# A change to a kernel

A Trainium2 kernel in raw Bass. Each change is traced through the code before it is run; then its result is given, and at the end why.

## The inputs

From the reference program:

~~~python
kernel_name = 'mk_xattn_ffn_d1_seqx_r2_6bf6b0'
~~~

The reference program's inputs, by name, type and shape:

~~~text
x: float32 [32, 512, 512]
ctx_1024: float32 [32, 512, 512]
L0_ffn_W_exp: float32 [512, 2048]
L0_ffn_b_exp: float32 [2048]
L0_ffn_up_weights: float32 [11, 1024, 2, 2]
L0_ffn_up_bias: float32 [2048]
L0_ffn_down_weights: float32 [11, 1024, 2, 2]
L0_ffn_W_con: float32 [2048, 512]
L0_ffn_b_con: float32 [512]
L0_ffn_down_bias: float32 [512]
~~~

## The kernel

This version passes the check below. Parts that the changes do not touch are left out, as marked.

~~~python
import concourse.bass as bass
from concourse import mybir
from contextlib import ExitStack
def xattn_ffn_program(nc, x_in, ctx_in, w_exp, b_exp, up_w, up_bias, down_w, w_con, b_con, down_bias, out):
    f32 = mybir.dt.float32
    f32r = mybir.dt.float32r
    i32 = mybir.dt.int32
    ALU = mybir.AluOpType
    ACT = mybir.ActivationFunctionType
    P = 128
    B, S, D = x_in.shape
    H = w_exp.shape[1]
    KD = D // P
    KH = H // P
# ... lines 15 to 17 left out
    E = P // KH
    R = P // E
# ... lines 20 to 31 left out
    NX = 16
# ... lines 33 to 53 left out
    with es:
        def sb(name, shape, dt=f32, stack=es):
            return stack.enter_context(nc.sbuf_tensor(name, shape, dt))
        def sem(name):
            return es.enter_context(nc.semaphore(name))
# ... lines 59 to 64 left out
        LX = sb("LX", [P, 2, KH, P], stack=fold)
# ... lines 66 to 107 left out
        ident = sb("ident", [P, P])
        scr = sb("scr", [P, 8 * P])
        carry = sb("carry", [P, D // Q])
        keep = sb("keep", [P, T + 1], i32)
        st1 = sb("st1", [P, J, 6])
        mv1 = sb("mv1", [P, J, 2])
        ve1 = sb("ve1", [P, J])
        rstd1 = sb("rstd1", [P, J])
        st2 = sb("st2", [P, J, 6])
        mv2 = sb("mv2", [P, J, 2])
        ve2 = sb("ve2", [P, J])
        rstd2 = sb("rstd2", [P, J])
        neg_half = sb("neg_half", [P, J])
        wait_pad = sb("wait_pad", [P, J + 1])
        eps = sb("eps", [P, J])
        gelu_bias = sb("gelu_bias", [P, KH])
        hc_up = scr[:, 0:HIGH * PAIRS * 4].rearrange("p (s m e) -> p s m e", s=HIGH, m=PAIRS)
        same_e = scr[:, 128:128 + E]
        bias_rows = scr[0:2 * KH, 256:256 + P]
        bcol = scr[:, 384:384 + 2 * KH]
        yb = scr[:, 448:448 + KH]
        ybt = scr[:, 512:512 + 4 * PAIRS].rearrange("p (e m) -> p e m", e=4)
        high_half = scr[:, 640:640 + R * KH // 2]
        high_full = scr[:, 768:768 + R * KH]
        bias_tmp = kvT[:, :, :].rearrange("p b i -> p (b i)")
        gelu_even = scr[:, 576:576 + KH]
        rank_matrix = scr[:, 768:768 + P]
        def rank_major(a):
            return a.rearrange("p (e r) -> p r e", e=E)
        def flat(a):
            return a.rearrange("p a b -> p (a b)")
        low_src = [flat(Z[:, 0:8, :]), flat(wcon[:, 8:16, :])]
        low_parts = [csrc_a[:, :], csrc_b[:, :]]
        low_rows = [a.rearrange("k (s n) -> k s n", s=2)
                    for a in (Z[0:KH, 8, 0:4 * P], flat(LX[:, 1, 0:4, :])[0:KH])]
        low_lanes = [flat(a)[0:KH, 0:6 * P].rearrange("k (n m) -> k n m", m=P)
                     for a in (Z[:, 14:16, :], wcon[:, 0:2, :])]
        top_src = [flat(Z[:, 10:12, :]), flat(WT[:, 8:10, :])]
        top_parts = [parts_up[:, :], csrc_a[:, 8 * P:16 * P]]
        top_choice = flat(HX[:, 0, 0:8, :]).rearrange("p (o b m) -> p o b m", o=4, b=2)
        part_choice = flat(HX[:, 0, 8:12, :]).rearrange("p (s b m) -> p s b m", s=2, b=2)
        high_src = [flat(HX[:, 1, 0:8, :]), flat(HX[:, 1, 8:16, :])]
# ... lines 150 to 161 stand in the diff
        ctx_loaded = [sem("ctxa_loaded"), sem("ctxb_loaded")]
        out_stored = sem("out_stored")
        last_stored = sem("last_stored")
        ident_zero = sem("ident_zero")
        ident_ready = sem("ident_ready")
        sel_zero = sem("sel_zero")
        sel_ready = sem("sel_ready")
        const_ready = sem("const_ready")
        const_base = sem("const_base")
        neg_ready = sem("neg_ready")
        mask_ready = sem("mask_ready")
        sel_rounded = sem("sel_rounded")
        parts_zeroed = [sem("parts_up_zeroed"), sem("parts_dn_zeroed")]
        coef_hi = sem("coef_hi")
        coef_lo = sem("coef_lo")
        coef_spread = sem("coef_spread")
        path_product = sem("path_product")
        low_matrix_ready = sem("low_matrix_ready")
        high_matrix_ready = sem("high_matrix_ready")
        bcol_turned = sem("bcol_turned")
        bcol_kept = sem("bcol_kept")
        bias_low = sem("bias_low")
        yb_kept = sem("yb_kept")
        yb_step = sem("yb_step")
        gelu_even_ready = sem("gelu_even_ready")
        rank_matrix_ready = sem("rank_matrix_ready")
        gelu_ranked = sem("gelu_ranked")
        gelu_bias_ready = sem("gelu_bias_ready")
        fold_made = sem("fold_made")
        fold_kept = {"act": sem("fold_kept_act"), "dve": sem("fold_kept_dve")}
        hi_split = sem("hi_split")
        neg_ident_ready = sem("neg_ident_ready")
        hi_taken = sem("hi_taken")
        bias_row_ready = sem("bias_row_ready")
        high_loaded = [sem("high_up_loaded"), sem("high_dn_loaded")]
        HIGH_LOADS = KH - 1
        wsum_ready = sem("wsum_ready")
        top_spread = sem("top_spread")
        top_zeroed = sem("top_zeroed")
        top_sel_ready = sem("top_sel_ready")
        sel_padded = sem("sel_padded")
        lanes_ready = sem("lanes_ready")
# ... lines 204 to 289 left out
        PLAIN = range(len(WHOLE), PARTED[0])
        def low_part(dn, stage, lane):
            rows, off, n = src_place(stage)
            return low_parts[dn][lane:lane + rows, off:off + n].rearrange("q (b x) -> q b x", b=2)
        def low_whole(dn, stage):
            rows, off, n = src_place(stage)
            return low_src[dn][0:rows, off:off + n].rearrange("q (x b) -> q b x", b=2)
        def parts_zero(dn):
            first, last = src_place(PARTED[0])[1], sum(src_place(PARTED[-1])[1:])
            return low_parts[dn][:, first:last].bitcast(f32)
        def spreads(dn, stage):
            return dn * (LOWS + HIGH) + stage + 1
        SPREAD_ORDER = (list(range(LOWS + HIGH)), [*range(PARTED[0]), *range(LOWS, LOWS + HIGH), *PARTED])
        def spread_count(dn, stage):
            return dn * (LOWS + HIGH) + SPREAD_ORDER[dn].index(stage) + 1
        UP_DONE = LOWS + HIGH
        ALL_DONE = 2 * UP_DONE
        def path_stage(eng, cur, prev, coef, stage):
            lanes, outer = coef.shape[0], coef.shape[1]
            return eng.tensor_tensor(out=cur.rearrange("p (o a l) -> p o a l", o=outer, a=2),
                                     in0=prev.rearrange("p (o l) -> p o l", o=outer).unsqueeze(2)
                                     .to_broadcast([lanes, outer, 2, 1 << stage]), in1=coef, op=ALU.mult)
        def top_part(dn, lane):
            return top_parts[dn][lane:lane + 4].rearrange("q (b x) -> q b x", b=2)
        def top_whole(dn):
            return top_src[dn][0:4].rearrange("q (x b) -> q b x", b=2)
        TOP_PLACE = ((4, 0, 1, 2), (0, 1, 2, 3))
        TOPS = len(TOP_PLACE[0])
        TOP_FREED = (None, PARTED[0] - 1, PARTED[0], LOWS - 1)
        def w1_columns(w, r):
            return w[:, :, :, r * E:(r + 1) * E].rearrange("p k c e -> p c k e")
        Zd = Z[:, :, :].rearrange("p a b -> p (a b)").rearrange("p (c h) -> p c h", c=KD)
        def kept(kind, i, bank):
            whole = bank[:, :]
            if kind == "WT":
                return WT[:, i, :], whole
            if kind == "low_up":
                return low_folded[:, i, :], whole
            if kind == "high_up":
                return w1_columns(W1f, i), whole.rearrange("p (c k e) -> p c k e", c=KD, e=E)
            if kind == "turn_high":
                return HX[:, 1, 4 * i:4 * i + 4, :].rearrange("p a b -> p (a b)"), whole
            if kind == "high_dn":
# ... lines 333 to 339 stand in the diff
            assert kind == "back"
            return wcon[:, i, :], whole
        def w2_slot(i):
            slot = W2_USE[i][0]
            if slot in W2_W1F:
                return w2s[:, W2_W1F[slot]:W2_W1F[slot] + 2, :]
            if slot in W2_DIRECT:
                par, kk = W2_DIRECT[slot]
                return w2r[:, par, kk, :, :]
            if slot == W2_APART:
                return w2s[:, 1:NP + 2:NP, :]
            return w2x[:, W2_NEXT_X[slot], :, :]
        def w2_space_free(eng, i):
            slot, use = W2_USE[i]
            if use:
                eng.wait_ge(w2_stored[slot], use * NX)
            elif slot in W2_W1F:
                eng.wait_ge(w1_lo, NG * (W2_W1F[slot] % NP + 1))
            elif slot == W2_APART:
                eng.wait_ge(w1_lo, NG)
            elif slot == 5:
                eng.wait_ge(w1_lo, NG * (NP - 1))
            elif slot == 12:
                eng.wait_ge(w1_lo, NG * NP)
        def wait_w2_stored(eng, k):
            slot, use = W2_USE[W2_ORDER.index(k)]
            eng.wait_ge(w2_stored[slot], (use + 1) * NX)
        def w1_stage(n, g):
            m0, m1 = GROUPS[g]
            if n % 2:
                return w1r[:, m0:m1, :, :]
            pos, first = ((6, 0), (6, 2), (4, 0))[g]
            return xop[:, pos, :, :, :].rearrange("p v c n -> p (v c n)").rearrange("p (m a n) -> p m a n", m=4, a=2)\
                [:, first:first + m1 - m0, :, :]
        def w1_store_of(n, g):
            return w1_stored[n % 2][g], n // 2
        def w1_group(n, g):
            p = W1_ORDER[n]
            if g == 0:
                return W1f[:, p, :, :].rearrange("p (m c) n -> p m (c n)", m=2)
            if g == 1:
                return W1f[:, p + NP, 2:4, :].rearrange("p (m c) n -> p m (c n)", m=1)
            return stmp[:, n % 2, :, :]
# ... lines 383 to 403 left out
        def load_high(eng, weights, dn):
            for b in range(HIGH):
                rows, off, n = src_place(b)
                top = KH >> (b + 1)
                src = weights[LOW + b].rearrange("(i l e n) x y -> i e l (n x y)", i=top, e=E, n=R)
                dst = high_src[dn][0:rows, off:off + n].rearrange("q (l n) -> q l n", l=1 << b)
                for i in range(top):
                    eng.dma_start(dst[i * E:(i + 1) * E], src[i]).then_inc(high_loaded[dn], NX)
# ... lines 412 to 423 left out
        def _(sp):
# ... lines 425 to 442 left out
            up_src = up_dram.rearrange("k (e r) d -> (k e) (r d)", e=E)
# ... lines 444 to 448 left out
            wcon_src = w_con.rearrange("(k e r) d -> (k e) (r d)", e=E, r=R)
# ... lines 450 to 556 left out
            end = U - 1
            for j in range(J):
                store_last_row(sp, j, (0, 1))
            sp.wait_ge(out_stored, end * (2 * G * NX) + J * G * NX)
            sp.wait_ge(last_stored, G * NX)
        @block.gpsimd
        def _(pool):
            nc.gpsimd.memset(ident[:, :], 0.0).then_inc(ident_zero, 1)
            pool.wait_ge(ident_zero, 1)
            nc.gpsimd.affine_select(out=ident[:, :], in_=ident[:, :], compare_op=ALU.not_equal, fill=1.0, base=0,
                                    pattern=[[-1, P]], channel_multiplier=1).then_inc(ident_ready, 1)
            pool.wait_ge(sel_zero, 1)
            def choose(a, stage):
                rows = (P // 2) >> stage
                for bit in range(2):
                    v = a[0:rows, bit, :].rearrange("q (a b) -> q a b", b=1 << stage)
                    nc.gpsimd.affine_select(out=v, in_=v, compare_op=ALU.not_equal, fill=1.0, base=bit,
                                            pattern=[[-1, P >> stage], [0, 1 << stage]], channel_multiplier=2)\
                        .then_inc(sel_ready, 1)
            def choose_high(b):
                top = KH >> (b + 1)
                for bit in range(2):
                    v = sel[0:E * top, b, bit, :].rearrange("q (i t l e) -> q i t l e", t=2, l=1 << b, e=E)[:, :, bit]
                    nc.gpsimd.affine_select(out=v, in_=v, compare_op=ALU.not_equal, fill=1.0, base=0,
                                            pattern=[[-E, top], [0, 1 << b], [-1, E]], channel_multiplier=1)\
                        .then_inc(sel_ready, 1)
            nc.gpsimd.memset(sel_parts[:, :, :, :].bitcast(f32), 0.0).then_inc(sel_padded, 1)
            nc.gpsimd.memset(top_sel[:, :, :, :].bitcast(f32), 0.0).then_inc(sel_padded, 1)
            pool.wait_ge(sel_zero, 2)
            for stage in reversed(PARTED):
                choose(part_choice[:, stage - PARTED[0]], stage)
            v = top_choice[0:Q].rearrange("q o b (h m) -> q o b h m", h=2)
            for bit in range(2):
                nc.gpsimd.affine_select(out=v[:, :, bit, bit, :], in_=v[:, :, bit, bit, :], compare_op=ALU.not_equal,
                                        fill=1.0, base=0, pattern=[[-1, 4], [0, P // 2]], channel_multiplier=1)\
                    .then_inc(top_sel_ready, 1)
            for stage in reversed(PLAIN):
                choose(sel[:, HIGH + stage - PLAIN[0]], stage)
            load_coefs(pool, down_w, 1)
            nc.gpsimd.memset(parts_zero(1), 0.0).then_inc(parts_zeroed[1], 1)
            load_high(pool, down_w, 1)
            for b in range(HIGH):
# ... lines 599 to 605 stand in the diff
            nc.gpsimd.memset(top_parts[1].bitcast(f32), 0.0).then_inc(top_zeroed, 1)
            def high_matrix(dn):
                pool.wait_ge(path_product, ALL_DONE if dn else UP_DONE)
                pool.wait_ge(mask_ready, 1)
                if dn:
                    pool.wait_ge(coef_spread, ALL_DONE)
                nc.gpsimd.tensor_tensor(
                    out=HX[:, dn, :, :].rearrange("p r (k e) -> p r k e", e=E),
                    in0=high_full.rearrange("p (r k) -> p r k", r=R).unsqueeze(3).to_broadcast([P, R, KH, E]),
                    in1=same_e.unsqueeze(1).unsqueeze(1).to_broadcast([P, R, KH, E]), op=ALU.mult)\
                    .then_inc(high_matrix_ready, 1)
            def rstd_rows(t):
                pool.wait_ge(mean1_ready, t * J + J)
                nc.gpsimd.tensor_tensor(out=ve1[:, :], in0=mv1[:, :, 1], in1=eps[:, :], op=ALU.add).then_inc(eps1_added, 1)
                pool.wait_ge(eps1_added, t + 1)
                nc.gpsimd.tensor_tensor(out=rstd1[:, :], in0=ve1[:, :], in1=neg_half[:, :], op=ALU.pow)\
                    .then_inc(rstd1_ready, 1)
            def rstd_gated(t, js=range(J)):
                for j in js:
                    pool.wait_ge(mean2_ready, t * J + (j + 1))
                    nc.gpsimd.tensor_tensor(out=ve2[:, j:j + 1], in0=mv2[:, j, 1:2], in1=eps[:, j:j + 1], op=ALU.add)\
                        .then_inc(eps2_added, 1)
                    pool.wait_ge(eps2_added, t * J + (j + 1))
                    nc.gpsimd.tensor_tensor(out=rstd2[:, j:j + 1], in0=ve2[:, j:j + 1], in1=neg_half[:, j:j + 1],
                                            op=ALU.pow).then_inc(rstd2_ready, 1)
            def add_bias(t, h, x, js=range(J)):
                for j in js:
                    pool.wait_ge(xn_ready, t * J + (j + 1))
                    nc.gpsimd.tensor_tensor(out=x[:, J * h + j, :], in0=x[:, J * h + j, :], in1=bias_row[:, :],
                                            op=ALU.add).then_inc(bias_added, 1)
            def weight_sums(n):
                p = W1_ORDER[n]
                a11, a12 = w1_group(n, 0)[:, 0, :], w1_group(n, 0)[:, 1, :]
                a21 = W1f[:, p + NP, 0:2, :].rearrange("p c n -> p (c n)")
                a22 = w1_group(n, 1)[:, 0, :]
                s2, s1, s3, s4 = (stmp[:, n % 2, i, :] for i in range(4))
                wait(pool, w1_lo, (n - 1) * NG)
                nc.gpsimd.tensor_tensor(out=s1, in0=a21, in1=a22, op=ALU.add).then_inc(wsum_ready, 1)
                pool.wait_ge(wsum_ready, 4 * n + 1)
                nc.gpsimd.tensor_tensor(out=s2, in0=s1, in1=a11, op=ALU.subtract).then_inc(wsum_ready, 1)
                nc.gpsimd.tensor_tensor(out=s3, in0=a11, in1=a21, op=ALU.subtract).then_inc(wsum_ready, 1)
                pool.wait_ge(wsum_ready, 4 * n + 3)
# ... lines 648 to 663 left out
            weight_sums(5)
            rstd_gated(1, (3,))
            weight_sums(6)
            weight_sums(7)
            pool.wait_ge(bias_row_ready, 1)
            add_bias(1, 1, xs[0], (0, 1))
            add_bias(1, 1, xs[0], (2, 3))
            pool.wait_ge(coef_loaded, NX)
            pool.wait_ge(yb_kept, 1)
            n = 0
            def step(ins):
                nonlocal n
                n += 1
                ins.then_inc(yb_step, 1)
            for bit in range(HIGH):
                v = yb.rearrange("p (h s l) -> p h s l", s=2, l=1 << bit)
                c = hc_up[:, bit, :, :].rearrange("p (h l) e -> p h l e", l=1 << bit)
                tt = ybt.rearrange("p e (h l) -> p e h l", l=1 << bit)
                if n:
                    pool.wait_ge(yb_step, n)
                for e in range(4):
                    step(nc.gpsimd.tensor_tensor(out=tt[:, e], in0=v[:, :, e % 2, :], in1=c[:, :, :, e], op=ALU.mult))
                pool.wait_ge(yb_step, n)
                for o in range(2):
                    step(nc.gpsimd.tensor_tensor(out=v[:, :, o, :], in0=tt[:, 2 * o], in1=tt[:, 2 * o + 1], op=ALU.add))
            pool.wait_ge(yb_step, n)
            nc.gpsimd.tensor_tensor(out=gelu_even, in0=yb, in1=bcol[:, KH:2 * KH], op=ALU.add)\
                .then_inc(gelu_even_ready, 1)
            pool.wait_ge(m_done, NM)
            add_bias(0, 0, xs[0])
            def body(u, x):
                for h in range(2):
                    rstd_rows(u * 2 + h)
                    rstd_gated(u * 2 + h)
                    add_bias(u * 2 + h, h, x)
            for u in range(1, U):
                body(u, xs[u % 2])
            end = U - 1
            pool.wait_ge(ya_out, U * J)
            for g in range(G):
                pool.dma_start(out_rows[g, end * 2], xs[end % 2][Q * g:Q * g + Q, 0:J, :]).then_inc(last_stored, NX)
        @block.scalar
# ... lines 706 to 713 stand in the diff
                if kind == "low_dn":
                    act.wait_ge(fold_made, n + 1)
                    w2_space_free(act, i)
                    act.activation(w2_slot(i)[:, 0, :], bank[:, :], ACT.Copy).then_inc(hi_split, 1)
                    if i % 2:
                        act.wait_ge(hi_taken, i // 2 + 1)
                        act.activation(w2_slot(i - 1)[:, 1, :], ps_f[(n - 1) % 3][:, :], ACT.Copy)\
                           .then_inc(fold_kept["act"], 1)
                elif FOLD[n][2] == "act":
                    act.wait_ge(fold_made, n + 1)
                    act.activation(*kept(kind, i, bank), ACT.Copy).then_inc(fold_kept["act"], 1)
            def square(u, h):
                act.wait_ge(ctx_loaded[h], (u + 1) * (G * NX))
                act.activation(ctx_rows_of(h), ctx_rows_of(h), ACT.Square).then_inc(squared, 1)
            def coefs_hi(dn, stage):
                act.wait_ge(low_loaded[dn], LOW_LOADS * NX)
                act.wait_ge(parts_zeroed[dn], 1)
# ... lines 731 to 737 stand in the diff
                for g in groups:
                    if g == 2:
                        act.wait_ge(wsum_ready, 4 * n + 4)
                    stored, count = w1_store_of(n, g)
                    wait(act, stored, count * NX)
                    act.activation(w1_stage(n, g)[:, :, 0, :], w1_group(n, g), ACT.Copy).then_inc(w1_hi, 1)
            def tokens_hi(u, m, first):
                if not first:
                    act.wait_ge(m_done, u * PER + (m + 1 - NM))
                if m in (0, 1):
                    if first:
                        wait_kept(act, "tokens", J - 1)
                    else:
                        act.wait_ge(xT_moved[0], moved_by(u))
                elif m == 5:
                    if first:
                        wait_kept(act, "tokens", 2 * J - 1)
                    else:
                        act.wait_ge(xT_moved[1], moved_by(u))
                else:
                    act.wait_ge(xsum_ready, u * 4 + {3: 1, 4: 2, 2: 3, 6: 4}[m])
                act.activation(xop[:, XPOS[m], 0, :, :], x_source(m), ACT.Copy).then_inc(xhi_ready, 1)
            def top_hi(dn):
                act.wait_ge(top_loaded[dn], NX)
                act.wait_ge(top_zeroed, dn + 1)
                act.activation(top_part(dn, 0), top_whole(dn), ACT.Copy).then_inc(coef_hi, 1)
            act.wait_ge(ident_ready, 1)
            act.activation(scr[:, 1016:1024], ident[:, 0:8], ACT.Gelu)
            for k in range(KH):
                if k == KH // 2:
                    for stage in PARTED:
                        coefs_hi(0, stage)
                    top_hi(0)
                    act.dma_start(bias_row[:, :], b_con.partition_broadcast(P)).then_inc(bias_loaded, NX)
                    act.dma_start(bias_tmp, down_bias.partition_broadcast(P)).then_inc(bias_loaded, NX)
                    for stage in PARTED:
                        coefs_hi(1, stage)
                fold_step("WT", k)
            for k in range(KH):
# ... lines 777 to 782 stand in the diff
            act.wait_ge(path_product, UP_DONE)
            act.wait_ge(mask_ready, 1)
            for e in range(E):
                last = act.activation(HX[:, 0, :, :].rearrange("p r (k e) -> p r k e", e=E)[:, :, :, e],
                                      high_full.rearrange("p (r k) -> p r k", r=R), ACT.Copy, scale=same_e[:, e:e + 1])
            last.then_inc(high_matrix_ready, 1)
            for r in range(R):
                fold_step("high_up", r)
                if r == 6:
# ... lines 792 to 806 stand in the diff
            weights_hi(1)
            for r in range(3, 8):
                fold_step("high_dn", r)
            weights_hi(2)
            for r in range(8, 12):
                fold_step("high_dn", r)
            weights_hi(3)
            fold_step("high_dn", 12)
            for i in range(2):
                fold_step("tokens", i)
            for r in range(13, R):
                fold_step("high_dn", r)
            for i in range(2, J):
                fold_step("tokens", i)
            weights_hi(4)
            for q in range(KH // 4):
                fold_step("turn_low", q)
            for k in range(4):
                fold_step("back", k)
            weights_hi(5)
            for k in range(4, 10):
                fold_step("back", k)
            for i in range(J, J + 2):
                fold_step("tokens", i)
            weights_hi(6)
            for k in range(10, KH):
                fold_step("back", k)
            for i in range(J + 2, 2 * J):
                fold_step("tokens", i)
            tokens_hi(0, 0, True)
            for k in range(2):
                fold_step("low_dn", k)
            tokens_hi(0, 1, True)
            for k in range(2, 4):
                fold_step("low_dn", k)
            weights_hi(7)
            for k in range(4, 6):
                fold_step("low_dn", k)
            tokens_hi(0, 3, True)
            for k in range(6, 8):
                fold_step("low_dn", k)
            tokens_hi(0, 5, True)
            for k in range(8, W2_BEHIND):
# ... lines 850 to 852 left out
            def body(u, par, first, last):
                def copy(p, i, bank, m):
                    act.wait_ge(m_done, u * PER + (p * NM + m + 1))
                    act.activation(st[:, i, :], bank[:, :], ACT.Copy).then_inc(copied, 1)
# ... lines 857 to 866 left out
                def round_g(p, q, n):
# ... lines 868 to 870 left out
                    act.activation(ghi[:, p % 2, q, :], g32[:, q, :], ACT.Copy).then_inc(ghi_ready, 1)
                for p in range(NP):
# ... lines 873 to 887 left out
                    if first and p == 0:
# ... lines 889 to 897 left out
                        act.activation(gelu_bias[:, :], ps_yb[:, 0:KH], ACT.Copy).then_inc(gelu_bias_ready, 1)
# ... lines 899 to 938 left out
        def _(dve):
# ... lines 940 to 950 left out
            nc.vector.reduce_sum(same_e, ident[:, :].rearrange("p (k e) -> p e k", e=E), axis=mybir.AxisListType.X)\
# ... lines 952 to 959 left out
            def path_products(dn, first, stages, places, full, spare, outer):
                prev = None
                for stage in range(stages):
# ... lines 963 to 966 left out
                    if prev is None:
                        last = nc.vector.tensor_copy(cur.rearrange("p (o a l) -> p o a l", o=outer, a=2),
                                                     spread_view(ps[bank][:, col:col + n], first, stage, outer))
                    else:
                        dve.wait_ge(path_product, spreads(dn, first + stage - 1))
                        banks = max(1, n // 512)
                        m = n // banks
                        for c in range(banks):
                            coef = spread_view(ps[bank + c][:, col:col + m], first, stage, outer // banks)
                            last = path_stage(nc.vector, cur[:, c * m:(c + 1) * m],
                                              prev[:, c * m // 2:(c + 1) * m // 2], coef, stage)
                    last.then_inc(path_product, 1)
# ... lines 979 to 998 left out
            def low_products(dn):
                if dn:
                    dve.wait_ge(low_matrix_ready, 1)
                path_products(dn, 0, LOWS, LOW_PLACE, half[:, :], flat(LX[:, dn, :, :]), KH)
            def top_products(dn):
                dve.wait_ge(path_product, spreads(dn, LOWS - 1))
                for c, bank in enumerate(TOP_PLACE[dn]):
                    dve.wait_ge(top_spread, dn * TOPS + c + 1)
                    whole, paths = LX[:, dn, 4 * c:4 * c + 4, :], half[:, 2 * c * P:2 * (c + 1) * P]
                    coef = spread_view(ps[bank][:, :], 0, LOW - 1, KH // 4)
                    if dn:
                        last = nc.vector.tensor_tensor(
                            out=whole.rearrange("p o (r a e) -> p o a e r", r=R, a=2),
                            in0=paths.rearrange("p (o e r) -> p o e r", o=KH // 4, r=R).unsqueeze(2)
                            .to_broadcast([P, KH // 4, 2, E // 2, R]),
                            in1=coef.rearrange("p o a (e r) -> p o a e r", r=R), op=ALU.mult)
                    else:
                        last = path_stage(nc.vector, flat(whole), paths, coef, LOW - 1)
# ... lines 1017 to 1362 left out
                nc.vector.tensor_tensor(out=x_end[:, J + j, :], in0=end_bank[j][:, :], in1=x_end[:, J + j, :], op=ALU.add)\
                    .then_inc(yb_out, 1)
            low_part_end(2)
            add_b(end, NP - 2, x_end, J - 1)
            low_part_end(3)
            for j in range(J):
                finish_end(j)
            for j in range(J):
                add_b_end(j)
        @block.tensor
        def _(pe):
            pe.wait_ge(ident_ready, 1)
            def spread(dn):
                def stage_spread(src, place, stage, choice, order):
                    rows, off, n = src_place(stage)
                    bank, col = place
                    v = src[0:rows, off:off + n].rearrange(order, o=KH, a=2, b=2)
                    for bit in range(2):
                        last = nc.tensor.matmul(ps[bank][:, col:col + n // 2], sel[0:rows, choice, bit, :],
                                                v[:, :, :, :, bit], start=(bit == 0), stop=(bit == 1))
                    last.then_inc(coef_spread, 1)
                def whole_spread(place, stage):
                    bank, col = place
                    n = 2 << stage
                    for i in range(n):
                        at = col + i * KH
                        last = nc.tensor.matmul(ps[bank][:, at:at + KH], low_lanes[dn][:, n - 2 + i, :], ident[0:KH, 0:KH],
                                                start=True, stop=True)
                    last.then_inc(coef_spread, 1)
                def parted_spread(place, stage):
                    rows, off, n = src_place(stage)
                    bank = place[0]
                    for c in range(n // 1024):
                        for bit in range(2):
                            at = off + bit * (n // 2) + c * 512
                            last = nc.tensor.matmul(ps[bank + c][:, :], sel_parts[:, stage - PARTED[0], bit, :],
                                                    low_parts[dn][:, at:at + 512],
                                                    start=(bit == 0), stop=(bit == 1))
                    last.then_inc(coef_spread, 1)
                def top(cs):
                    pe.wait_ge(top_sel_ready, 4)
                    pe.wait_ge(coef_lo, dn * PARTS + PARTS)
# ... lines 1405 to 1410 stand in the diff
                            last = nc.tensor.matmul(ps[TOP_PLACE[dn][c]][:, :], top_sel[:, c, bit, :],
                                                    top_parts[dn][:, bit * 512:(bit + 1) * 512],
                                                    start=(bit == 0), stop=(bit == 1))
                        last.then_inc(top_spread, 1)
                def low(stages):
                    pe.wait_ge(low_loaded[dn], LOW_LOADS * NX)
                    for stage in stages:
                        if dn:
                            pe.wait_ge(path_product, max(stage, 3) + 1)
                        if stage in WHOLE:
                            pe.wait_ge(lanes_ready, 3 * dn + 2 * stage + 1)
                            whole_spread(LOW_PLACE[stage], stage)
                        elif stage in PARTED:
                            i = stage - PARTED[0]
                            pe.wait_ge(sel_rounded, 2)
                            pe.wait_ge(coef_lo, dn * PARTS + i + 1)
                            parted_spread(LOW_PLACE[stage], stage)
                        else:
                            pe.wait_ge(sel_ready, 2 * (LOWS - stage))
                            stage_spread(low_src[dn], LOW_PLACE[stage], stage, HIGH + stage - PLAIN[0], "q (o l a b) -> q o a l b")
                def high(stages):
                    pe.wait_ge(high_loaded[dn], HIGH_LOADS * NX)
                    pe.wait_ge(sel_ready, 2 * (len(PARTED) + len(PLAIN) + HIGH))
                    if dn:
                        pe.wait_ge(path_product, UP_DONE)
                    for b in stages:
                        stage_spread(high_src[dn], HIGH_PLACE[b], b, b, "q (l o a b) -> q o a l b")
                return low, high, top
            def fold_step(kind, i):
                n = fold_at(kind, i)
                bank = ps_f[n % 3]
                if n >= 3:
                    who, count = kept_count[n - 3]
                    pe.wait_ge(fold_kept[who], count)
                if kind == "low_up":
                    nc.tensor.matmul(bank[:, :], LX[:, 0, i, :], WT[:, i, :], start=True, stop=True)\
                        .then_inc(fold_made, 1)
                    return
                if kind == "low_dn":
                    k = W2_ORDER[i]
                    wait_kept(pe, "back", k)
                    nc.tensor.matmul(bank[:, :], LX[:, 1, k, :], wcon[:, k, :], start=True, stop=True)\
                        .then_inc(fold_made, 1)
                    if i % 2:
                        pe.wait_ge(neg_ident_ready, 1)
                        pe.wait_ge(hi_split, i)
                        nc.tensor.matmul(ps_f[(n - 1) % 3][:, :], neg_ident[:, :], w2_slot(i - 1)[:, 0, :],
                                         start=False, stop=True, skip_group_check=True).then_inc(hi_taken, 1)
                    return
                if kind == "tokens":
                    pe.wait_ge(xn_ready, i + 1)
                for c in range(4):
                    o = bank[:, c * P:(c + 1) * P]
                    block_c = slice(c * P, (c + 1) * P)
                    if kind == "WT":
                        last = nc.tensor.transpose(o, wexp[:, c, i * P:(i + 1) * P], ident[:, :])
                    elif kind == "high_up":
                        last = nc.tensor.matmul(o, Z[:, i, block_c], HX[:, 0, i, :], start=True, stop=True)
                    elif kind == "turn_high":
                        last = nc.tensor.transpose(o, HX[:, 1, 4 * i + c, :], ident[:, :])
# ... lines 1471 to 1477 stand in the diff
                        last = nc.tensor.transpose(o, Zd[:, c, i * P:(i + 1) * P], ident[:, :])
                last.then_inc(fold_made, 1)
            spread_low, spread_high, spread_top = spread(0)
            spread_low_dn, spread_high_dn, spread_top_dn = spread(1)
            for k in range(KH):
                if k == KH // 2:
                    spread_low(range(LOWS))
                if k % 4 == 0:
                    pe.wait_ge(wexp_loaded[k // 4], NX)
                if k == 3 * KH // 4:
                    spread_top((0, 1))
                if k == 3 * KH // 4 + 2:
                    spread_top((2,))
                fold_step("WT", k)
            spread_top((3,))
            pe.wait_ge(low_matrix_ready, 1)
# ... lines 1494 to 1499 stand in the diff
            pe.wait_ge(high_matrix_ready, 1)
            for r in range(R):
                if r % 4 == 0:
                    pe.wait_ge(z_loaded[r // 4], NX)
                fold_step("high_up", r)
                if r == 3:
# ... lines 1506 to 1523 stand in the diff
                wait_kept(pe, "turn_high", r // 4)
                fold_step("high_dn", r)
                if r == R - 4:
                    for i in range(2):
                        fold_step("tokens", i)
            for i in range(2, J):
                fold_step("tokens", i)
# ... lines 1531 to 1537 stand in the diff
                if k == 10:
                    for i in range(J, J + 2):
                        fold_step("tokens", i)
                fold_step("back", k)
            for i in range(J + 2, 2 * J):
                fold_step("tokens", i)
            wait_kept(pe, "turn_low", KH // 4 - 1)
            def product(u, p, m, first):
                n = p * NM + m
                slot = n % RING
                if p == 0:
                    pe.wait_ge(xlo_ready, u * NM + (XPOS[m] + 1))
                if first and n < NM:
                    pe.wait_ge(w1_lo, NG * (NP - 1) + [m0 <= m < m1 for m0, m1 in GROUPS].index(True) + 1)
                else:
                    pe.wait_ge(w1_loaded[slot], u * (PER // RING * NX) + (n // RING + (slot == RING - 1)) * NX)
                if m == 0 and not (first and p == 0):
                    pe.wait_ge(gelu_ready, u * (NP * 4) + (p * 4 - 1))
                if m == 2:
                    pe.wait_ge(copied, u * (NP * 3) + (p * 3 + 1))
                if m == 3 and not (first and p == 0):
                    pe.wait_ge(h_ready, u * (NP * 3) + p * 3)
                if m == 4:
                    pe.wait_ge(copied, u * (NP * 3) + (p * 3 + 2))
                if m == 5:
                    pe.wait_ge(copied, u * (NP * 3) + (p * 3 + 3))
                if m == 6:
                    pe.wait_ge(h_ready, u * (NP * 3) + (p * 3 + 2))
                bank = (ps_b, ps_a, ps_b, ps_c, ps_b, ps_c, ps_b)[m]
                opens = m in (0, 1, 3)
                terms = [(w, v, c) for c in range(2) for w, v in ((0, 0), (0, 1), (1, 0))]
                for i, (w, v, c) in enumerate(terms):
                    last = nc.tensor.matmul(bank[:, :], w1r[:, slot, w, c * P:(c + 1) * P], xop[:, XPOS[m], v, c, :],
                                            start=(opens and i == 0), stop=(i == len(terms) - 1), skip_group_check=True)
                last.then_inc(m_done, 1)
            terms_of = ((ghi, 0), (ghi, 1), (glo, 0))
            def down_a(u, p, part, first):
                kk, js = part // 2, (0, 1) if part % 2 == 0 else (2, 3)
                q = (0, 3)[kk]
                if first and p == 0 and part == 0:
                    wait_kept(pe, "low_dn", KH - 2)
                    wait_kept(pe, "low_dn", KH - 1)
                if part == 0:
# ... lines 1581 to 1685 left out
~~~

## The check

Each version is built for the chip and then run in the instruction-level simulator with its race detector on. The run must end, and the outputs must be finite and agree with the reference within bounds. A version can fail by a data race, a semaphore race, a deadlock, NaN or inf, wrong values, a read of memory that it has not written, or a refusal by the build. The simulator fills memory that was never written with NaN and refuses most reads of bytes that still belong to an earlier tile.

## Change 1, to the kernel above

~~~diff
--- before.py
+++ after.py
@@ -150,12 +150,14 @@
         ps = [es.enter_context(nc.psum_tensor(f"ps{i}", [P, 512], f32)) for i in range(8)]
         ps_a, ps_b, ps_c, ps_yb = ps[0:4]
         ps_ya = ps[4:8]
+        bias_turned = ps[0][:, 512 - 2 * KH:512]
         end_bank = (ps_yb, ps_a, ps_c, ps_b)
         ps_f = ps[5:8]
         low_loaded = [sem("low_up_loaded"), sem("low_dn_loaded")]
         top_loaded = [sem("top_up_loaded"), sem("top_dn_loaded")]
         coef_loaded = sem("coef_loaded")
         bias_loaded = sem("bias_loaded")
+        bias_rows_loaded = sem("bias_rows_loaded")
         wexp_loaded = [sem(f"wexp_loaded{c}") for c in range(4)]
         wcon_loaded = [sem("wcon_low_loaded"), sem("wcon_high_loaded")]
         x_loaded = [sem("xa_loaded"), sem("xb_loaded")]
@@ -333,7 +335,8 @@
                 return Zd[:, :, :].rearrange("p c (k r e) -> p c k r e", k=KH, r=R)[:, :, :, i, :],\
                     whole.rearrange("p (c k e) -> p c k e", c=KD, e=E)
             if kind == "turn_low":
-                return LX[:, 1, 4 * i:4 * i + 4, :].rearrange("p a b -> p (a b)"), whole
+                return LX[:, 1, 4 * i:4 * i + 4, :].rearrange("p a (r e) -> p a r e", e=E),\
+                    whole.rearrange("p (a e r) -> p a r e", a=4, e=E)
             if kind == "tokens":
                 return raw[:, i // J, :, :].rearrange("p c (g j i) -> p c g j i", g=G, j=J)[:, :, :, i % J, :],\
                     whole.rearrange("p (c g i) -> p c g i", c=KD, g=G)
@@ -599,7 +602,7 @@
                 choose_high(b)
             nc.gpsimd.memset(neg_half[:, :], -0.5).then_inc(neg_ready, 1)
             nc.gpsimd.memset(eps[:, :], EPS).then_inc(neg_ready, 1)
-            pool.wait_ge(bias_loaded, 4 * NX)
+            pool.wait_ge(bias_loaded, 2 * NX)
             nc.gpsimd.tensor_tensor(out=bias_row[:, :], in0=bias_row[:, :], in1=bias_tmp, op=ALU.add)\
                 .then_inc(bias_row_ready, 1)
             pool.wait_ge(fold_made, fold_at("low_up", KH - 1) + 1)
@@ -706,8 +709,8 @@
         def _(act):
             load_coefs(act, up_w, 0)
             load_top(act, up_w, 0)
-            act.dma_start(bias_rows[0:KH, :], b_exp.rearrange("(k p) -> k p", p=P)).then_inc(bias_loaded, NX)
-            act.dma_start(bias_rows[KH:2 * KH, :], up_bias.rearrange("(k p) -> k p", p=P)).then_inc(bias_loaded, NX)
+            act.dma_start(bias_rows[0:KH, :], b_exp.rearrange("(k p) -> k p", p=P)).then_inc(bias_rows_loaded, NX)
+            act.dma_start(bias_rows[KH:2 * KH, :], up_bias.rearrange("(k p) -> k p", p=P)).then_inc(bias_rows_loaded, NX)
             def fold_step(kind, i):
                 n = fold_at(kind, i)
                 bank = ps_f[n % 3]
@@ -731,7 +734,6 @@
                 act.activation(low_part(dn, stage, 0), low_whole(dn, stage), ACT.Copy).then_inc(coef_hi, 1)
             def weights_hi(n, groups=range(NG)):
                 if n == 0:
-                    act.wait_ge(bias_low, 1)
                     wait_kept(act, "high_up", R - 1)
                 if n == 1:
                     act.wait_ge(top_spread, 2 * TOPS)
@@ -777,6 +779,11 @@
                 fold_step("low_up", k)
                 if k == 1:
                     square(0, 0)
+                if k == 3:
+                    act.wait_ge(bcol_turned, 1)
+                    act.activation(bcol, bias_turned, ACT.Copy).then_inc(bcol_kept, 1)
+            act.wait_ge(bias_low, 1)
+            act.activation(yb, bias_turned[:, 0:KH], ACT.Copy).then_inc(yb_kept, 1)
             top_hi(1)
             act.dma_start(hc_up, up_w[LOW:LOW + HIGH].rearrange("s (m p) a b -> p s m (a b)", p=P))\
                .then_inc(coef_loaded, NX)
@@ -792,15 +799,11 @@
                     square(0, 1)
                     act.wait_ge(coef_spread, ALL_DONE)
                     act.activation(neg_ident[:, :], ident[:, :], ACT.Copy, scale=-1.0).then_inc(neg_ident_ready, 1)
-                if r == 13:
-                    act.wait_ge(bcol_turned, 1)
-                    act.activation(bcol, ps[4][:, 256:256 + 2 * KH], ACT.Copy).then_inc(bcol_kept, 1)
             for q in range(R // 4):
                 fold_step("turn_high", q)
             weights_hi(0)
             for r in range(3):
                 fold_step("high_dn", r)
-            act.activation(yb, ps[4][:, 256:256 + KH], ACT.Copy).then_inc(yb_kept, 1)
             act.wait_ge(high_matrix_ready, 2)
             act.activation(rank_matrix.rearrange("p (r e) -> p r e", e=E), rank_major(ident[:, :]), ACT.Copy)\
                .then_inc(rank_matrix_ready, 1)
@@ -1405,6 +1408,7 @@
                     for c in cs:
                         if dn:
                             pe.wait_ge(path_product, spreads(dn, LOWS - 1))
+                            pe.wait_ge(yb_kept, 1)
                         elif TOP_FREED[c] is not None:
                             pe.wait_ge(path_product, spreads(dn, TOP_FREED[c]))
                         for bit in range(2):
@@ -1471,7 +1475,7 @@
                     elif kind == "high_dn":
                         last = nc.tensor.matmul(o, wcon[:, i, block_c], HX[:, 1, i, :], start=True, stop=True)
                     elif kind == "turn_low":
-                        last = nc.tensor.matmul(o, LX[:, 1, 4 * i + c, :], rank_major(ident[:, :]), start=True, stop=True)
+                        last = nc.tensor.transpose(o, LX[:, 1, 4 * i + c, :], ident[:, :])
                     elif kind == "tokens":
                         last = nc.tensor.transpose(o, kv[:, i % J, block_c], ident[:, :])
                     elif kind == "back":
@@ -1494,6 +1498,16 @@
             for k in range(KH):
                 wait_kept(pe, "WT", k)
                 fold_step("low_up", k)
+                if k == 0:
+                    pe.wait_ge(bias_rows_loaded, 2 * NX)
+                    nc.tensor.transpose(bias_turned, bias_rows, ident[0:2 * KH, 0:2 * KH]).then_inc(bcol_turned, 1)
+                if k >= KH // 2:
+                    if k == KH // 2:
+                        pe.wait_ge(bcol_kept, 1)
+                    for i in (2 * k - KH, 2 * k - KH + 1):
+                        last = nc.tensor.matmul(bias_turned[:, i:i + 1], LX[:, 0, i, :], bcol[:, i:i + 1],
+                                                start=True, stop=True)
+            last.then_inc(bias_low, 1)
             spread_high(range(HIGH))
             spread_low_dn(range(PARTED[0]))
             spread_high_dn(range(HIGH))
@@ -1506,18 +1520,9 @@
                     spread_low_dn(PARTED)
                 if r == 9:
                     spread_top_dn((0, 1, 2, 3))
-                if r == 11:
-                    pe.wait_ge(path_product, ALL_DONE)
-                    pe.wait_ge(bias_loaded, 4 * NX)
-                    nc.tensor.transpose(ps[4][:, 256:256 + 2 * KH], bias_rows, ident[0:2 * KH, 0:2 * KH])\
-                        .then_inc(bcol_turned, 1)
             pe.wait_ge(high_matrix_ready, 2)
             for q in range(R // 4):
                 fold_step("turn_high", q)
-            pe.wait_ge(bcol_kept, 1)
-            for k in range(KH):
-                last = nc.tensor.matmul(ps[4][:, 256 + k:257 + k], LX[:, 0, k, :], bcol[:, k:k + 1], start=True, stop=True)
-            last.then_inc(bias_low, 1)
             for r in range(R):
                 if r % (R // 2) == 0:
                     pe.wait_ge(wcon_loaded[r // (R // 2)], NX)
@@ -1531,7 +1536,6 @@
             pe.wait_ge(low_matrix_ready, 2)
             for q in range(KH // 4):
                 fold_step("turn_low", q)
-            pe.wait_ge(yb_kept, 1)
             wait_kept(pe, "high_dn", R - 2)
             wait_kept(pe, "high_dn", R - 1)
             for k in range(KH):
~~~

### Trace

1. Hunks, in order.
 - `bias_turned = ps[0][:, 512 - 2 * KH:512]` is added, with semaphore `bias_rows_loaded`.
 - `kept("turn_low")` now writes `LX[:, 1, 4i:4i+4]` through an `a r e` view and reads the bank as `(a e r)`.
 - Pool waits `bias_loaded` for 2*NX in place of 4*NX.
 - The two `bias_rows` DMAs increment `bias_rows_loaded`.
 - `weights_hi(0)` loses `wait_ge(bias_low, 1)`.
 - On ACT, the `bcol` copy moves to low_up k == 3 and the `yb` copy to the end of low_up. Both now read bank 0 instead of bank 4.
 - PE's `top` for dn gains `wait_ge(yb_kept, 1)`.
 - `turn_low` becomes four transposes.
 - On PE, the bias transpose and 16 column matmuls move into the low_up loop. The old block at r == 11, the old column loop and the late `yb_kept` wait are removed.

2. Sizes. Scratch slices fix much: `rank_matrix` and `high_full` both start at 768 in a 1024-column `scr`, and `TOP_PLACE` with `KH // 4` outer groups fits four 512-column banks. These fit KH = 16, E = 8, R = 16. `bias_turned` is then columns 480 to 511 of bank 0, 32 columns, inside one bank. `bias_rows` is `scr[0:32, 256:384]`; the transpose gives [128, 32] with a 32x32 identity, the same shapes as the removed instruction.

3. Do the load counts still agree? NX = 16. ACT's DMAs of `bias_row` and `bias_tmp` give `bias_loaded` 32, and Pool waits for 32, the full total. The `bias_rows` pair gives 32 on its own semaphore, and PE waits for 32 before the transpose. Every count is a complete sum, so the partial-count hazard that the Trainium skill describes under "DMA: Bandwidth & Descriptors" does not apply. The split is sound.

4. Is bank 0 free when the transpose at k == 0 writes it? Up's top spread c = 1 fills the whole of bank 0, and `top_products(0)` reads it on DVE. PE issues the transpose after `wait_ge(low_matrix_ready, 1)`, the wait that admits reads of the finished `LX[:, 0]`. A finished matrix implies the bank has been consumed; the increment itself is in left-out lines. The printed order supports it.

5. The column loop by hand. At k = 8, PE waits `bcol_kept >= 1`, then i = 0, 1. At k = 11, i = 6, 7. At k = 15, i = 14, 15. All 16 columns are covered once. `matmul(bias_turned[:, i:i+1], LX[:, 0, i, :], bcol[:, i:i+1])` overwrites transposed columns, which ACT already copied to `bcol` before its increment. Each matmul is its own group with start and stop, so no accumulation relies on older bits. `last` is bound from the i = 15 matmul, so `bias_low` rises once, after it; matmuls complete in program order per the skill's TensorE page.

6. Can the loop deadlock? ACT reaches its k == 3 block after its low_up steps 0 to 3 and waits `bcol_turned`, which PE raised after step 0. PE at k = 8 waits `bcol_kept`; its earlier ring waits reach only back to step k - 3 = 5. ACT's path from k = 3 to its copy needs nothing from PE beyond k = 3. `square(0, 0)` at k == 1 waits on context loads, as before. ACT then waits `bias_low`, which needs low_up 15 on PE and keeps up to step 12; ACT has issued all its own low_up keeps by then. No cycle.

7. The `yb` copy: does later PE work strike bank 0 while ACT reads 480 to 495? After `bias_low`, PE runs `spread_high` and `spread_low_dn(range(PARTED[0]))` without waiting on `yb_kept`. `TOP_FREED` says bank 0 is released by stage `PARTED[0] - 1`, so plain and whole stages live in bank 0. `whole_spread` uses KH columns times `2 << stage`: 32, 64, 128, 256 for stages 0 to 3, total 480. This leaves exactly 32 columns, if packed from column 0; `LOW_PLACE` is left out. Bytes then stay disjoint from `bias_turned`.

8. Is the shared bank alone a fault? The skill's PSUM page says a TensorE write and a ScalarE read in one bank and quadrant collide even at different columns. The PE write of dn stage 0 and the ACT `yb` read have no printed order. Against that, up's `spread_low` increments `coef_spread` per stage and goes on writing bank 0, while `path_products` consumes stage by stage on DVE; whether that product waits per stage is in a left-out line, though `spread_count` is a per-stage count. If so, the passing program already overlaps different columns of a bank under the same check, pointing to a check by bytes. This stays open as a risk.

9. Whole-bank overwrite by dn top c = 0 in bank 0: `pe.wait_ge(yb_kept, 1)` now precedes it, so ACT's read is complete. ACT's `yb` copy precedes its high_up steps, so PE at r == 9 can meet this wait. The removed late `yb_kept` wait is thereby subsumed on PE.

10. `weights_hi(0)` without `bias_low`: `wait_kept(act, "high_up", R - 1)` follows high_up 15 on PE, which is issued after the bias matmuls; ACT itself also waited `bias_low` earlier. Closed.

11. Scratch: `bcol` is 384:416 and `yb` 448:464, clear of `bias_rows` 256:384, `high_half` from 640 and `hc_up`. Pool reads both after `yb_kept`; that copy follows the `bcol` copy on ACT and its `bias_low` wait. Earlier writes meet no printed other user.

12. `turn_low` values. Old: out[m, (r e)] = LX[(e r), m]. New: the transpose yields out[m, (e r)], and the copy reads `(a e r)` as `a r e` into `(r e)`. Same result; the views are [P, 4, 16, 8] on both sides, fp32, three free dims. The destination is overwritten after `fold_made`, when all four transposes have finished.

13. Weighing: counts, values and cycles close. The riskiest access is ACT's `yb` read of bank 0 beside PE's dn spreads; 480 columns of stages leave it the last 32, and the added `yb_kept` wait stops the full-bank write. A bank-level rule in the detector, or another packing, would turn this into a race. The forecast is a pass, with that reserve.

Verdict before the run: it passes the check (chance of passing: 67 in 100).

### Result

The version failed with a data race.

~~~text
PsumBankConflict: PSUM bank conflict (core 0): Activation READ(ps0) and the earlier PE WRITE(ps0) both use PSUM bank 0, partitions 0-31, and nothing orders them: the earlier instruction is PE instruction #131 and engine Activation is only synchronized with PE instructions through #121.
Prior Instruction I-16714 :  PE Matmult out=[dt.float32@ps0_set+464:[[512, 128], [1, 16]]] in=[dt.float32@ident_set:[[128, 16], [1, 16]], dt.float32@wcon_set+128:[[8192, 16], [1, 128]]] start_tensor_calc=True stop_tensor_calc=True tile_size=(32, 128) tile_position=(0, 0)  update:S[coef_spread]++1
Current Instruction I-4435 : ACT Activation wait:S[bias_low]>=1 out=[dt.float32@scr_set+448:[[1024, 128], [1, 16]]] in=[dt.float32@ps0_set+480:[[512, 128], [1, 16]], 0, 1, 0] func=ActivationFunctionType.Copy  update:S[yb_kept]++1
~~~

## Trying a fix

Step 8 left this open: PE #131, a whole-stage `low_lanes` matmul at ps0+464, and ACT's `yb` read at ps0+480 share bank 0. `bias_low` orders ACT only through PE #121. PE needs `yb_kept` before any spread after `bias_low`.

~~~diff
--- before.py
+++ after.py
@@ -1509,4 +1509,5 @@
                                                 start=True, stop=True)
             last.then_inc(bias_low, 1)
+            pe.wait_ge(yb_kept, 1)
             spread_high(range(HIGH))
             spread_low_dn(range(PARTED[0]))
~~~

Every PE write after the bias columns now follows ACT's `yb` read, and DVE's reads of those spreads follow in turn, wherever `HIGH_PLACE` lies. ACT reaches the copy with only `low_up` results and `bias_low`, all issued before the new wait, so no cycle shows. The `bcol` read is already fenced by `bcol_kept`. The remaining risk is a later fault in the moved scratch writes or the `turn_low` views, which the stopped run may not have reached. Chance of passing: 85 in 100.

The patched version passed the check.

The run confirms that the order cures the reported conflict; the patched version was not run on a chip. "any spread" is too wide: only bank-0 writes need it, and `HIGH_PLACE` is left out. "only `low_up` results and `bias_low`" omits `bcol_turned` and `ctx_loaded`, among others; no cycle follows. PE gives up overlap of `spread_high` with the `yb` copy. If `spread_high` avoids bank 0, the wait could follow it.

## Why change 1 failed

The rule, from the message and the Trainium skill's PSUM page: PE and Activation must be ordered on one bank and 32-partition quadrant, whatever the columns. Before the change the scratch lay in bank 4, written after `ALL_DONE`, and after the bias columns PE's printed steps wrote only `ps_f` until it waited for `yb_kept`. A chip could be harmed where the accesses overlap in time: the skill measured `PSUM_COLLISION`, disjoint columns included.

The trace in hindsight. Step 8 found the very pair and the rule, then discounted them to a mere reserve: "pointing to a check by bytes". That rested on an unseen DVE wait in the passing program, which is no evidence about the checker, and it outweighed a rule cited from the skill. Step 7's "Bytes then stay disjoint" and step 13's reliance on the last 32 columns answer the wrong question, since the bank decides.

The printed code pointed to the fault, though `LOW_PLACE` and the writers of `lanes_ready` are left out and only the message settles it: `TOP_PLACE` and `TOP_FREED` suggest that stages before `PARTED[0]` use bank 0, and no printed wait between `bias_low` and the writes of `spread_low_dn(range(PARTED[0]))` is on ACT's `yb` copy. The added wait in `top` comes after those writes.

Step 7's "if packed from column 0" did not settle placement: the message's write is lane 1, the second block of stage 0, so that stage starts at column 448. The step also gives stages 2 and 3 to `whole_spread`, while `low_lanes` holds six lanes, enough for stages 0 and 1; this does not change the outcome.

To carry over. When a change moves scratch into spare columns of a PSUM bank that another stage uses, list every access to that bank by any engine, and check that each two accesses by different engines to one 32-partition quadrant are ordered; disjoint columns give no order.
